# A change to a kernel

A Trainium2 kernel in raw Bass. Each change is traced through the code before it is run; then its result is given, and at the end why.

## The inputs

From the reference program:

~~~python
kernel_name = 'mk_cond_seq_d2_seqx_r8_4e81e3'
~~~

The reference program's inputs, by name, type and shape:

~~~text
x: float32 [2, 512, 144]
cond_1152: float32 [2, 144]
L0_cond_w_adaln: float32 [144, 864]
L0_cond_b_adaln: float32 [864]
L0_cond_w_qkv: float32 [144, 432]
L0_cond_b_qkv: float32 [432]
L0_cond_w_proj: float32 [144, 144]
L0_cond_b_proj: float32 [144]
L0_cond_w_gate: float32 [144, 4]
L0_cond_w1: float32 [4, 144, 576]
L0_cond_b1: float32 [4, 576]
L0_cond_w2: float32 [4, 576, 144]
L0_cond_b2: float32 [4, 144]
L1_cond_w_qkv: float32 [144, 432]
L1_cond_b_qkv: float32 [432]
L1_cond_w_proj: float32 [144, 144]
L1_cond_b_proj: float32 [144]
L1_cond_w_fc1: float32 [144, 576]
L1_cond_b_fc1: float32 [576]
L1_cond_w_fc2: float32 [576, 144]
L1_cond_b_fc2: float32 [144]
L1_cond_w_ada: float32 [144, 864]
L1_cond_b_ada: float32 [864]
~~~

## The kernel

This version passes the check below. Parts that the changes do not touch are left out, as marked.

~~~python
from contextlib import ExitStack
import concourse.bass as bass
from concourse import mybir
F32 = mybir.dt.float32
BF16 = mybir.dt.bfloat16
I32 = mybir.dt.int32
ALU = mybir.AluOpType
ACT = mybir.ActivationFunctionType
AX = mybir.AxisListType
P = 128
B, N, C = 2, 512, 144
NT = N // P
NH, HD = 16, 9
CR = C - P
E, HID = 4, 4 * C
CH = E * HID // P
E2 = E // 2
CHH = CH // 2
CH1 = -(-HID // P)
QKV = 3 + NT // 2
L = 2
EPS = 1e-6
SCALE = HD ** -0.5
PARTS = 3
PAIRS = PARTS * PARTS * HD
MROW = PAIRS
MPARTS = 2
SROWS = MROW + MPARTS
G = 4
HG = NH // G
UNIT_LEAD = 6
OW = 32
STACK = {0: ((0, 2), (16, 1), (32, 0)), 1: ((49, 1), (65, 0)), 2: ((82, 0),)}
BIAS_ROWS = (48, 81, 98)
ROWS = 99
MASK1, MASK2 = 49, 82
WCOLS = {}
_at = 0
for _name, _n in (("qkv0", 3 * C), ("proj0", C), ("gate", E), ("w1", E * HID),
                  ("qkv1", 3 * C), ("proj1", C), ("fc1", HID)):
    WCOLS[_name] = (_at, _n)
    _at += _n
WN = _at
def schedule():
    s = [("ada", 0, 0), ("ln", 0, 0), ("ada", 0, 1), ("ada", 0, 2), ("turn", 0, 0, "a"), ("ada", 1, 0),
         ("ln", 0, 1), ("qkv", 0, 0, 0, QKV), ("ada", 1, 1), ("ada", 1, 2), ("turn", 0, 1, "a"), ("qkv", 0, 1, 0, QKV)]
    s += [("max", 0, u) for u in range(UNIT_LEAD)]
    for l in range(L):
        n0 = B * l
        after = {(4, 3): [("osplit", l, 0)], (5, 0): [("turn", l, 0, "a")], (5, 2): [("proj", l, 0), ("ln", l, 2)],
                 (7, 0): [("turn", l, 0, "b")]}
        if l == 0:
            after[7, 1] = [("gate", 0)]
        else:
            after[0, 3] = [("turn", l, 1, "a")]
            after[1, 0] = [("qkv", l, 1, 0, 1)]
            after[1, 1] = [("qkv", l, 1, 1, 2)]
            after[1, 2] = [("qkv", l, 1, 2, 3)]
            after[1, 3] = [("qkv", l, 1, 3, QKV)]
        for g in range(B * HG):
            for k in range(NT):
                s += [("slot", n0, g, k)] + after.get((g, k), [])
        s += [("tail", n0, 0), ("tail", n0, 1), ("tail", n0, 2), ("osplit", l, 1)]
        if l == 0:
            s += [("fc1", 0, 0, 0, CHH), ("turn", 0, 1, "a"), ("fc2", 0, 0, 0, 2), ("proj", 0, 1), ("ln", 0, 3),
                  ("fc2", 0, 0, 2, NT), ("fc1", 0, 1, 0, CHH), ("turn", 0, 1, "b"), ("fc2", 0, 1, 0, 2),
                  ("gate", 1), ("fc2", 0, 1, 2, NT)]
            s += [("ln", 1, 0), ("fc1", 1, 0, 0, CHH), ("turn", 1, 0, "a"), ("fc2", 1, 0, 0, 2),
                  ("qkv", 1, 0, 0, QKV), ("fc2", 1, 0, 2, NT), ("fc1", 1, 1, 0, 5), ("max", B, 0),
                  ("fc1", 1, 1, 5, 7), ("max", B, 1), ("fc1", 1, 1, 7, CHH)]
            for j in range(NT):
                s += [("max", B, 2 + j), ("fc2", 1, 1, j, j + 1)]
            s += [("ln", 1, 1)]
        else:
            s += [("mlp1", 0, 0, 0, 1), ("turn", 1, 1, "a"), ("proj", 1, 1), ("ln", 1, 3), ("mlp1", 0, 0, 1, CH1),
                  ("mlp2", 0), ("turn", 1, 1, "b"), ("mlp1", 1, 0, 0, CH1), ("mlp2", 1)]
    return s
SCHED = schedule()
LATE0, LATE1 = 10, 6
PIECES = (((0, G), (G, 2 * G), (2 * G, NH)), tuple((h, h + G) for h in range(0, NH, G)))
PIECES_AT = (((0, 1), (0, 3), (1, 1), (1, 3)), ((2, 0), (2, 1), (2, 3), (3, 1)))
def pieces_after(stage):
    if stage[0] == "qkv" and stage[2] == 0 and stage[4] == QKV:
        return [(B * stage[1], piece) for piece in range(len(PIECES[0]))]
    if stage[0] == "slot" and stage[2:] in PIECES_AT[stage[1] // B]:
        return [(stage[1] + 1, PIECES_AT[stage[1] // B].index(stage[2:]))]
    return []
def unit_of(stage):
    u = stage[2] if stage[0] == "max" else NT * stage[2] + stage[3] + UNIT_LEAD if stage[0] == "slot" else None
    return u if u is not None and u < B * NH else None
def tiles_of(stage):
    return stage[3:5] if stage[0] == "max" and len(stage) > 3 else (0, NT)
def turns_pair(stage):
    if stage[0] not in ("max", "slot") or tiles_of(stage)[1] < NT:
        return None
    u = stage[2] if stage[0] == "max" else NT * stage[2] + stage[3] + UNIT_LEAD
    return (NH * stage[1] + u) // 2 - 1 if u % 2 == 0 and 2 <= u <= B * NH else None
def m_landed(pair):
    return (pair % 4, 16 * (pair // 4 + 1)) if 2 * pair < NH else (pair % 4, 16 * ((pair - NH // 2) // 4 + 1))
def finishes(stage):
    if stage[0] == "slot" and stage[2]:
        return stage[2] - 1, stage[3]
    if stage[0] == "tail":
        return B * HG - 1, stage[2]
    return None, None
def banks_used(stage):
    kind, s, t = stage[0], 0, 0
    if kind == "ada":
        t = B if stage[1:] == (0, 0) else 1
    elif kind == "turn":
        t = 2
    elif kind == "qkv":
        t = stage[4] - stage[3]
    elif kind == "proj":
        s = NT // 2
    elif kind == "gate":
        s = 1
    elif kind in ("fc1", "mlp1"):
        t = stage[4] - stage[3]
    elif kind == "fc2":
        s = E2 * (stage[4] - stage[3])
    elif kind == "mlp2":
        s = NT
    if kind == "slot":
        t += G
    u = unit_of(stage)
    if u is not None:
        s += tiles_of(stage)[1] - tiles_of(stage)[0]
    if turns_pair(stage) is not None:
        t += 1
    if finishes(stage)[1] == 2:
        s += 1
    return s, t
S_AT, T_AT = [0], [0]
# ... lines 135 to 138 left out
WHERE = {}
for _i, _stage in enumerate(SCHED):
    WHERE[_stage] = _i
PAIR_STAGE = [i for i, stage in enumerate(SCHED) if turns_pair(stage) is not None]
def pair_turned(pair):
    return T_AT[PAIR_STAGE[pair] + 1]
def tile_used(i):
    _, l, b, buf = SCHED[i]
    if buf == "b":
        return max(j for j, s in enumerate(SCHED)
                   if j > i and (s[:2] == ("fc1" if l == 0 else "mlp1", b)))
    first = min(j for j, s in enumerate(SCHED) if j > i and s[0] in ("qkv", "proj"))
    return max(j for j, s in enumerate(SCHED) if s[:3] == SCHED[first][:3])
BACK_STAGE = [i for i, stage in enumerate(SCHED) if finishes(stage)[1] == 2]
def turned_back(gn):
    return S_AT[BACK_STAGE[gn] + 1]
def scores_ended(n):
    n0, b = n - n % B, n % B
    return T_AT[WHERE[("slot", n0, HG * (b + 1) - 1, NT - 1)]] + G
def hidden_parts(e):
    lo, parts = (e % E2) * HID, []
    while lo < (e % E2 + 1) * HID:
        hi = min((lo // P + 1) * P, (e % E2 + 1) * HID)
        parts.append((lo // P, lo % P, lo % P + hi - lo))
        lo = hi
    return parts
def added_before(i):
    same = [j for j in range(i) if SCHED[j][0] == "fc2" and SCHED[j][1] == SCHED[i][1] and
            SCHED[j][3] < SCHED[i][4] and SCHED[i][3] < SCHED[j][4]]
    return same[-1] + 1 if same else i
def turned_at(i):
    kind, b = SCHED[i][0], SCHED[i][2 if SCHED[i][0] in ("qkv", "proj") else 1]
    buf = "a" if kind in ("qkv", "proj") else "b"
    return T_AT[max(j for j in range(i) if SCHED[j][0] == "turn" and SCHED[j][2:] == (b, buf)) + 1]
def hidden_made(i, c):
    for j in range(i - 1, -1, -1):
        if SCHED[j][0] in ("fc1", "mlp1") and SCHED[j][3] <= c < SCHED[j][4]:
            return T_AT[j] + c - SCHED[j][3] + 1
def build(nc, t, out):
    ctx = ExitStack()
    with ctx:
        def sb(name, shape, dt=F32):
            return ctx.enter_context(nc.sbuf_tensor(name, shape, dt))
        def sem(name):
            return ctx.enter_context(nc.semaphore(name))
        banks = [ctx.enter_context(nc.psum_tensor(f"bank{i}", [P, 512], F32)) for i in range(8)]
        S_BANKS, T_BANKS, O_BANKS = banks[0:3], banks[3:6], banks[6:8]
        NS, NTB = len(S_BANKS), len(T_BANKS)
        qk_dram = nc.dram_tensor("qk_parts", (B * L, 2, PARTS, HD * NH, N), BF16, kind="Internal").ap()
        mod_dram = nc.dram_tensor("modulation", (L, 3, B, 2, C), F32, kind="Internal").ap()
# ... lines 189 to 193 left out
        before = sb("before", [P, E, E])
        wqkv = [sb(f"wqkv{l}", [P, 3 * C]) for l in range(L)]
# ... lines 196 to 203 left out
        wstk = sb("wstk", [ROWS, WN], BF16)
# ... lines 205 to 214 left out
        mod = [sb(f"mod{l}", [P, B, 6, C]) for l in range(L)]
        x = sb("x", [P, B, NT, C])
        hN = sb("hN", [P, NT, C])
        stN = sb("stN", [P, NT, 100], BF16)
        rest = sb("rest", [P, NT, CR])
        oN = [sb(f"oN{b}", [P, NT, C]) for b in range(B)]
        hT = {"a": [sb("hTa", [P, N])] * B, "b": [sb(f"hTb{b}", [P, N]) for b in range(B)]}
        hS = {"a": [sb("hSa", [ROWS, N], BF16)] * B, "b": [sb(f"hSb{b}", [ROWS, N], BF16) for b in range(B)]}
        Qs = [sb(f"Qs{b}", [P, NH, N], BF16) for b in range(B)]
        Ks = [sb(f"Ks{b}", [P, NH, N], BF16) for b in range(B)]
        Va = [sb(f"Va{b}", [P, NT, NH, OW]) for b in range(B)]
        prob = sb("prob", [P, 2 * G * N])
        probs = prob[:, :].rearrange("p (k g n) -> p k g n", k=2, g=G)
        oT = sb("oT", [P, 2, N])
        nmax = sb("nmax", [P, 2, 2 * NT])
        mpart = sb("mpart", [P, 2, MPARTS, 2 * NT], BF16)
        mT = sb("mT", [MPARTS * 2 * NT, 2, P], BF16)
        rec = sb("rec", [P, NT, G])
        big = sb("big", [P, CHH * N])
        hmid = big[:, :].rearrange("p (c n) -> p c n", n=N)
        wraw = big[0:ROWS, 0:WN]
# ... lines 236 to 259 left out
        ld_c = sem("ld_c")
        ld_ada = [sem(f"ld_ada{l}") for l in range(L)]
        ld_qkv = sem("ld_qkv")
        ld_raw = [sem("ld_raw0"), sem("ld_raw1")]
        ld_w = [sem(f"ld_w{l}") for l in range(L)]
        c_ready = sem("c_ready")
        ones_ready = sem("ones_ready")
        ones_in = sem("ones_in")
        v_ready = [sem(f"v_ready{b}") for b in range(B)]
        s_full, s_free = sem("s_full"), sem("s_free")
        t_full, t_free = sem("t_full"), sem("t_free")
        silu_exp = sem("silu_exp")
        silu_done = sem("silu_done")
# ... lines 273 to 284 left out
        m_in = [sem(f"m_in{i}") for i in range(4)]
# ... lines 286 to 296 left out
        def _(sp):
            def row(v):
                return v.rearrange("(a n) -> a n", a=1)
# ... lines 300 to 328 left out
            for i, stage in enumerate(SCHED):
# ... lines 330 to 341 left out
                for n, piece in pieces_after(stage):
                    b, parts = n % B, qk_dram[n]
                    sp.wait_ge(qk_out[n], 4 * 16)
                    if n >= B:
                        sp.wait_ge(t_full, scores_ended(n - B))
                    lo, hi = PIECES[b][piece]
                    cols, done = slice(lo * N, hi * N), qk_in[n][piece]
                    src = parts[1].rearrange("j (d h) n -> d j (h n)", h=NH)[:, :, cols]
                    for i_ in range(PARTS):
                        r = HD * PARTS * i_
                        sp.dma_start(Ks[b][r:r + HD * PARTS, lo:hi, :], src).then_inc(done, 16)
                    src = parts[0].rearrange("i (d h) n -> (i d) (h n)", h=NH)[:, cols]
                    for j in range(PARTS):
                        sp.dma_start(Qs[b][j:PAIRS:PARTS, lo:hi, :], src).then_inc(done, 16)
                if stage[0] == "ada" and stage[1:] != (0, 0):
                    _, l, part = stage
                    sp.wait_ge(t_free, T_AT[i + 1])
                    sp.dma_start(mod_dram[l, part], mod_row[l, part]).then_inc(mod_out, 16)
                if stage == ("max", 0, UNIT_LEAD - 1):
                    sp.wait_ge(mod_out, 16 * (3 * L - 1))
                if stage[0] == "slot" and late:
                    done, place, source = late.pop(0)
                    sp.dma_start(place, source).then_inc(done, 16)
                pair = turns_pair(stage)
                if pair is not None and 2 * pair < NH:
                    n, h = 2 * pair // NH, 2 * pair % NH
                    sp.wait_ge(t_free, T_AT[i + 1])
                    sp.dma_start(Qs[n % B][MROW:SROWS, h:h + 2, :], mT[:, pair % 2, :]).then_inc(m_in[pair % 4], 16)
        @block.gpsimd
        def _(pool):
            G_ = nc.gpsimd
# ... lines 373 to 394 left out
            def link(ins):
                step[0] += 1
                ins.then_inc(pool_step, 1)
                pool.wait_ge(pool_step, step[0])
            def split_weights(a, n):
                raw, stk = wraw[:, a:a + n], wstk[:, a:a + n]
                link(G_.tensor_copy(stk, raw))
                link(G_.tensor_scalar(stk, stk, mask1[0:ROWS, 0:1], 0.0, ALU.mult, ALU.add))
                link(G_.tensor_tensor(raw, raw, stk, ALU.add))
                link(G_.tensor_copy(stk, raw))
                link(G_.tensor_scalar(stk, stk, mask2[0:ROWS, 0:1], 0.0, ALU.mult, ALU.add))
                return G_.tensor_tensor(stk, raw, stk, ALU.add)
# ... lines 407 to 445 left out
        def _(dve):
            V = nc.vector
            step = [0]
            def signal(ins):
                step[0] += 1
                ins.then_inc(dve_step, 1)
                return step[0]
            def link(ins):
                dve.wait_ge(dve_step, signal(ins))
            def take(at):
                dve.wait_ge(s_full, at + 1)
                return S_BANKS[at % NS]
            turn_stages = [i for i, stage in enumerate(SCHED) if stage[0] == "turn"]
            prepared = [0]
            def natural_free():
                if prepared[0]:
                    dve.wait_ge(t_full, T_AT[turn_stages[prepared[0] - 1] + 1])
                prepared[0] += 1
# ... lines 464 to 481 left out
            def heads_innermost(l):
                a = WCOLS[f"qkv{l}"][0]
                for src, dst in ((wqkv[l][:, :], wqk[l][:, :]), (wstk[:, a:a + 3 * C], wqk_stk[l][:, :])):
                    for w in range(2):
                        ins = V.tensor_copy(dst[:, w * P:(w + 1) * P].rearrange("p (d h) -> p d h", h=NH),
                                      src[:, w * C:(w + 1) * C].rearrange("p (h d) -> p d h", d=HD)[:, 0:HD - 1, :])
                    ins = V.tensor_copy(dst[:, 2 * P:2 * C], src[:, HD - 1:2 * C:HD])
                ins.then_inc(w_ready, 1)
            def norm(bs, l, b, shift, scale, amid=True):
                for c in range(B)[bs]:
                    for k in range(NT):
                        ins = V.bn_stats(stats[:, c, k, :], x[:, c, k, :])
                done = signal(ins)
                yield
                dve.wait_ge(dve_step, done)
                for c in range(B)[bs]:
                    for k in range(NT):
                        ins = V.bn_aggr(mv[:, c, k, :], stats[:, c, k, :])
                done = signal(ins)
                yield
                dve.wait_ge(dve_step, done)
                natural_free()
                def centre(tiles):
                    for k in tiles:
                        ins = V.scalar_tensor_tensor(hN[:, k, :], x[:, b, k, :], mv[:, b, k, 0:1],
                                                     mod[l][:, b, scale, :], ALU.subtract, ALU.mult)
                    return ins
                done = signal(V.tensor_scalar(var[:, bs, :], mv[:, bs, :, 1], EPS, None, ALU.add))
                yield
                dve.wait_ge(dve_step, done)
                r, bits = rs[:, bs, :], rs[:, bs, :].bitcast(I32)
                done = signal(V.tensor_single_scalar(bits, var[:, bs, :].bitcast(I32), 1, ALU.arith_shift_right))
                yield
                dve.wait_ge(dve_step, done)
                done = signal(V.tensor_scalar(bits, bits, -1.0, float(0x5F3759DF), ALU.mult, ALU.add))
                yield
                dve.wait_ge(dve_step, done)
                for newton in range(3):
                    if amid:
                        centre([newton])
                    done = signal(V.tensor_tensor(nw[:, bs, 0, :], r, r, ALU.mult))
                    yield
                    dve.wait_ge(dve_step, done)
                    if amid and newton == 1:
                        centre([3])
                    done = signal(V.scalar_tensor_tensor(nw[:, bs, 1, :], nw[:, bs, 0, :], -0.5, var[:, bs, :],
                                                         ALU.mult, ALU.mult))
                    yield
                    dve.wait_ge(dve_step, done)
                    done = signal(V.scalar_tensor_tensor(r, nw[:, bs, 1, :], 1.5, r, ALU.add, ALU.mult))
                    yield
                    dve.wait_ge(dve_step, done)
                if not amid:
                    dve.wait_ge(t_free, T_AT[WHERE[("ada", 0, 0)] + 1])
                    done = signal(centre(range(NT)))
                    yield
                    dve.wait_ge(dve_step, done)
                yield from norm_end(l, b, shift)
            def norm_end(l, b, shift):
                for k in range(NT):
                    ins = V.scalar_tensor_tensor(hN[:, k, :], hN[:, k, :], rs[:, b, k:k + 1], mod[l][:, b, shift, :],
                                                 ALU.mult, ALU.add)
                done = signal(ins)
                yield
                dve.wait_ge(dve_step, done)
                yield from split_stack(hN[:, :, P:C])
            def norm_again(l, b, shift, scale):
                natural_free()
                for k in range(NT):
                    ins = V.scalar_tensor_tensor(hN[:, k, :], x[:, b, k, :], mv[:, b, k, 0:1], mod[l][:, b, scale, :],
                                                 ALU.subtract, ALU.mult)
                done = signal(ins)
                yield
                dve.wait_ge(dve_step, done)
                yield from norm_end(l, b, shift)
            beside = []
            def advance():
                while beside:
                    if next(beside[0], "ended") != "ended":
                        return
                    beside.pop(0)
            def finish():
                while beside:
                    advance()
            def split_max_first(pair, s_at):
                if pair >= 2:
                    dve.wait_ge(t_full, pair_turned(pair - 2))
                dve.wait_ge(s_free, s_at)
                V.tensor_copy(mpart[:, pair % 2, 0, :], nmax[:, pair % 2, :]).then_inc(m_first, 1)
            def split_max_second(pair):
                dve.wait_ge(m_first, pair + 1)
                V.tensor_tensor(mpart[:, pair % 2, 1, :], nmax[:, pair % 2, :], mpart[:, pair % 2, 0, :],
                                ALU.subtract).then_inc(m_split, 1)
            def gate_rows(l, b, gate, tiles):
                return mod[l][:, b, gate, :].unsqueeze(1).to_broadcast([P, tiles, C])
            def split_chunk(n, c, copied):
                rows = (P, P, 2 * NH)[c]
                f, q = qkf[n][0:rows, c, :], qkp[n]
                dve.wait_ge(t_free, copied)
                done = signal(V.tensor_tensor(f, f, q[0:rows, c, 0, :], ALU.subtract))
                yield
                dve.wait_ge(dve_step, done)
                done = signal(V.tensor_copy(q[0:rows, c, 1, :], f))
                yield
                dve.wait_ge(dve_step, done)
                V.tensor_tensor(q[0:rows, c, 2, :], f, q[0:rows, c, 1, :], ALU.subtract).then_inc(qk_split, 1)
            def add_experts(b):
                done = signal(V.tensor_tensor(y[:, :, :], y[:, :, :], gate_rows(0, b, 5, NT), ALU.mult))
                yield
                dve.wait_ge(dve_step, done)
                done = signal(V.tensor_tensor(x[:, b], x[:, b], y[:, :, :], ALU.add))
                yield
                dve.wait_ge(dve_step, done)
            def add_mlp(b, read):
                dve.wait_ge(s_free, read)
                done = signal(V.tensor_tensor(y[:, :, :], y[:, :, :], gate_rows(1, b, 5, NT), ALU.mult))
                yield
                dve.wait_ge(dve_step, done)
                V.tensor_tensor(x[:, b], x[:, b], y[:, :, :], ALU.add).then_inc(x_ready, 1)
            V.memset(onesb, 1.0).then_inc(ones_ready, 1)
            for r in BIAS_ROWS:
                V.memset(stN[:, :, r:r + 1], 1.0)
            V.memset(ones[:, :], 1.0)
            V.memset(siluBr[:, :, :], 1.0)
            link(V.memset(Va[0][:, :, :, :], 0.0))
            V.memset(Va[0][:, :, :, HD:HD + 1], 1.0).then_inc(v_ready[0], 1)
            for i, stage in enumerate(SCHED):
                kind, s_at = stage[0], S_AT[i]
                if kind == "ada":
                    if stage[1:] == (0, 0):
# ... lines 612 to 637 left out
                elif kind == "turn":
                    finish()
                    if prepared[0] == 1:
                        dve.wait_ge(ld_qkv, 16)
                        dve.wait_ge(w_split, 1)
                        heads_innermost(0)
                elif kind == "qkv":
                    _, l, b, first, last = stage
                    n = B * l + b
                    chunks = [c for c in range(3) if first <= c < last]
                    if n == B * L - 1:
                        for c in chunks:
                            beside.append(split_chunk(n, c, T_AT[i] + c - first + 1))
                        continue
                    finish()
                    chunks = [split_chunk(n, c, T_AT[i] + c + 1) for c in chunks]
                    for part in range(PARTS):
# ... lines 655 to 748 left out
                if u is not None:
                    pair, odd = (NH * stage[1] + u) // 2, u % 2
                    half = pair % 2
                    for k in range(*tiles_of(stage)):
                        bank = take(s_at + k - tiles_of(stage)[0])
                        V.tensor_reduce(nmax[:, half, odd * NT + k:odd * NT + k + 1], bank[:, :], AX.X, ALU.max,
                                        negate=True).then_inc(s_free, 1)
                        if k == 0 and not odd and u:
                            split_max_first(pair - 1, s_at)
                        elif k == 1 and not odd and u:
                            split_max_second(pair - 1)
                        else:
                            advance()
                            if stage[1] and u < B * NH // 2:
                                advance()
                if turns_pair(stage) is not None and u is None:
                    split_max_first(turns_pair(stage), s_at)
                    split_max_second(turns_pair(stage))
                g, k = finishes(stage)
                if k == 1 and kind == "tail":
                    gn = HG * stage[1] + g
                    dve.wait_ge(p_used, NT * (gn + 1))
                    dve.wait_ge(s_full, turned_back(gn - 2))
                    V.tensor_copy(oT[:, gn % 2, :], O_BANKS[gn % 2][:, :]).then_inc(o_copied, 1)
                if k == 2:
                    b, hg = g // HG, g % HG
# ... lines 775 to 778 left out
                    V.tensor_tensor(dst, o[:, :, :, 0:HD], rec[:, :, :].unsqueeze(3).to_broadcast([P, NT, G, HD]),
                                    ALU.mult).then_inc(s_free, 1)
                    dve.wait_ge(s_free, at + 1)
        @block.scalar
        def _(act):
            A = nc.scalar
            last_use = {}
            def take(at):
                act.wait_ge(t_full, at + 1)
                return T_BANKS[at % NTB]
# ... lines 789 to 796 left out
            for i, stage in enumerate(SCHED):
# ... lines 798 to 828 left out
                elif kind == "qkv":
# ... lines 830 to 837 left out
                    if n == B + 1 and first == 0:
                        act.wait_ge(s_full, S_AT[WHERE[("fc2", 1, 1, NT - 1, NT)] + 1])
                    for c in range(first, last):
                        bank = take(t_at + c - first)
                        if c < 3:
                            rows = (P, P, 2 * NH)[c]
                            A.activation(qkf[n][0:rows, c, :], bank[0:rows, :], ACT.Copy)
                            A.activation(qkp[n][0:rows, c, 0, :], bank[0:rows, :], ACT.Copy).then_inc(t_free, 1)
                            continue
                        if c == 3 and n < B:
                            act.wait_ge(v_ready[n], 1)
                        elif c == 3:
                            act.wait_ge(p_used, NT * HG * (n - 1))
                        k = c - 3
                        A.activation(Va[b][:, 2 * k:2 * k + 2, :, 0:HD],
                                     bank[:, 0:2 * C].rearrange("p (t h d) -> p t h d", t=2, d=HD),
                                     ACT.Copy).then_inc(t_free, 1)
                elif kind == "gate":
                    b = stage[1]
                    act.wait_ge(logit_ready, b + 1)
                    if b:
                        act.wait_ge(cw_ready, b)
                    A.activation(gex[:, :, :], lg[:, :, :], ACT.Exp).then_inc(gate_exp, 1)
                elif kind in ("fc1", "mlp1"):
                    lo, hi = stage[3:5]
                    prev = [j for j in range(i) if SCHED[j][0] in ("fc2", "mlp2")]
                    if prev and lo == 0:
                        act.wait_ge(s_full, S_AT[prev[-1] + 1])
                    if stage[:2] == ("mlp1", 0) and lo == 0:
                        act.wait_ge(qk_out[B * L - 1], 4 * 16)
                    if kind == "fc1" and stage[1:] == (0, 0, 0, CHH):
                        act.wait_ge(w_split, 4)
                    for c in range(lo, hi):
                        rows = P if kind == "fc1" else min(P, HID - c * P)
                        bank = take(t_at + c - lo)
                        A.activation(hmid[0:rows, c, :], bank[0:rows, :], ACT.Gelu_apprx_tanh).then_inc(t_free, 1)
                if kind == "slot":
                    _, n0, g, k = stage
                    done = NT * (HG * n0 + g) + k
                    if g == 0 and k == 0:
                        act.wait_ge(qk_out[n0], 4 * 16)
                    for j in range(G):
                        bank = take(t_at + j)
                        if done >= 2 and j == 0:
                            act.wait_ge(p_used, done - 1)
                        A.activation(probs[:, k % 2, j, :], bank[:, :], ACT.Exp, scale=SCALE).then_inc(t_free, 1)
                pair = turns_pair(stage)
                if pair is not None:
                    if pair >= 2:
                        at, count = m_landed(pair - 2)
                        act.wait_ge((m_in if 2 * (pair - 2) < NH else m_pool)[at], count)
                    bank = take(T_AT[i + 1] - 1)
                    A.activation(mT[:, pair % 2, :], bank[0:MPARTS * 2 * NT, 0:P // 2].bitcast(BF16), ACT.Copy)\
                        .then_inc(t_free, 1)
                g, k = finishes(stage)
                if k == 1 and kind == "slot":
                    gn = HG * stage[1] + g
                    act.wait_ge(p_used, NT * (gn + 1))
                    if gn >= 2:
                        act.wait_ge(s_full, turned_back(gn - 2))
                    A.activation(oT[:, gn % 2, :], O_BANKS[gn % 2][:, :], ACT.Copy).then_inc(o_copied, 1)
            for n, (b, tiles) in enumerate(((0, slice(0, NT)), (1, slice(0, NT // 2)), (1, slice(NT // 2, NT)))):
                act.wait_ge(x_ready, n + 1)
                act.dma_start(out[b].rearrange("(t p) c -> p t c", p=P)[:, tiles, :],
                              x[:, b, tiles, :]).then_inc(stored, 16)
            act.wait_ge(stored, 16 * 3)
        @block.tensor
        def _(pe):
            M = nc.tensor
            turns = [0]
            from_attention = set()
            def fill_s(at):
                if at >= NS:
                    pe.wait_ge(s_free, at - NS + 1)
                return S_BANKS[at % NS]
            def fill_t(at):
                if at >= NTB:
                    pe.wait_ge(t_free, at - NTB + 1)
                return T_BANKS[at % NTB]
            def stacked(name, lo, hi):
                a, _ = WCOLS[name]
                return wstk[:, a + lo:a + hi]
            def second(n0, g, k):
                gn = HG * n0 + g
                b, h0 = g // HG, G * (g % HG)
                if k == 0 and gn >= 2:
                    pe.wait_ge(o_copied, gn - 1)
                pe.wait_ge(t_free, T_AT[WHERE[("slot", n0, g, k)]] + G)
                for j in range(G):
                    ins = M.matmul(O_BANKS[gn % 2][OW * j:OW * (j + 1), :], Va[b][:, k, h0 + j, :],
                                   probs[:, k % 2, j, :], start=(k == 0), stop=(k == NT - 1), skip_group_check=True)
                ins.then_inc(p_used, 1)
            for i, stage in enumerate(SCHED):
# ... lines 931 to 961 left out
                elif kind == "qkv":
# ... lines 963 to 966 left out
                    pe.wait_ge(w_ready, 1 + l)
                    pe.wait_ge(*((ld_qkv, 16) if l == 0 else (ld_w[1], 16 * LATE1)))
                    for c, lo, cols in ((0, 0, P), (1, P, P), (2, 2 * P, 2 * NH)):
                        if first <= c < last:
                            bank = fill_t(t_at + c - first)
                            M.matmul(bank[0:cols, :], wqk[l][:, lo:lo + cols], h[:, :], start=True, stop=False)
                            pe.wait_ge(t_free, turned)
                            M.matmul(bank[0:cols, :], wqk_stk[l][:, lo:lo + cols], s[:, :],
                                     start=False, stop=True).then_inc(t_full, 1)
                    for k2 in range(max(first - 3, 0), last - 3):
                        bank = fill_t(t_at + 3 + k2 - first)
                        for k in range(2):
                            at = slice((2 * k2 + k) * P, (2 * k2 + k + 1) * P)
                            M.matmul(bank[:, k * C:(k + 1) * C], h[:, at], wqkv[l][:, 2 * C:3 * C],
                                     start=True, stop=False)
                            ins = M.matmul(bank[:, k * C:(k + 1) * C], s[:, at], stacked(f"qkv{l}", 2 * C, 3 * C),
                                           start=False, stop=True)
                        ins.then_inc(t_full, 1)
                elif kind == "proj":
                    _, l, b = stage
                    h, s = hT["a"][b], hS["a"][b]
                    turned = turned_at(i)
                    pe.wait_ge(t_free, turned - 1)
                    pe.wait_ge(w_split, 2 if l == 0 else 4)
                    pe.wait_ge(ld_w[l], 16 * (LATE1 if l else LATE0))
                    for k2 in range(NT // 2):
                        bank = fill_s(s_at + k2)
                        for k in range(2):
                            at = slice((2 * k2 + k) * P, (2 * k2 + k + 1) * P)
                            M.matmul(bank[:, k * C:(k + 1) * C], h[:, at], wproj[l][:, :], start=True, stop=False)
                            if k2 == 0 and k == 0:
                                pe.wait_ge(t_free, turned)
                            ins = M.matmul(bank[:, k * C:(k + 1) * C], s[:, at], stacked(f"proj{l}", 0, C),
                                           start=False, stop=True)
                        ins.then_inc(s_full, 1)
                elif kind == "gate":
                    b = stage[1]
# ... lines 1004 to 1043 left out
                elif kind == "mlp2":
                    for k in range(NT):
                        bank = fill_s(s_at + k)
                        for c in range(CH1):
                            rows = min(P, HID - c * P)
                            if k == 0:
                                pe.wait_ge(t_free, hidden_made(i, c))
                            ins = M.matmul(bank[:, 0:C], hmid[0:rows, c, k * P:(k + 1) * P], wfc2[0:rows, c, :],
                                           start=(c == 0), stop=(c == CH1 - 1))
                        ins.then_inc(s_full, 1)
                u = unit_of(stage)
                first, last = tiles_of(stage)
                for k4 in range(NT):
                    if u is not None and first <= k4 < last:
                        n, h_ = stage[1] + u // NH, u % NH
                        b = n % B
                        for piece, (lo, _) in enumerate(PIECES[b]):
                            if k4 == 0 and h_ == lo:
                                pe.wait_ge(qk_in[n][piece], 16 * 2 * PARTS)
                        bank = fill_s(s_at + k4 - first)
                        M.matmul(bank[:, :], Qs[b][0:MROW, h_, k4 * P:(k4 + 1) * P], Ks[b][0:MROW, h_, :],
                                 start=True, stop=True).then_inc(s_full, 1)
                    if kind == "slot":
                        _, n0, g, k = stage
                        b, h0 = g // HG, G * (g % HG)
                        if n0 == 0 and g == 0 and k == 0 and k4 == 0:
                            pe.wait_ge(ones_in, 16 * B)
                        if k == 0 and k4 % 2 == 0:
                            pair = (NH * n0 + G * g + k4) // 2
                            at, count = m_landed(pair)
                            pe.wait_ge((m_in if 2 * pair < NH else m_pool)[at], count)
                        bank = fill_t(t_at + k4)
                        M.matmul(bank[:, :], Ks[b][0:SROWS, h0 + k4, k * P:(k + 1) * P], Qs[b][0:SROWS, h0 + k4, :],
                                 start=True, stop=True).then_inc(t_full, 1)
                if kind == "slot" and (g or k):
                    second(n0, *((g, k - 1) if k else (g - 1, NT - 1)))
# ... lines 1080 to 1095 left out
def kernel(**inputs):
# ... lines 1097 to 1102 left out
    for name, value in inputs.items():
        a = _np.ascontiguousarray(value)
        arrays[f"in_{name}_dram"] = a
        args[name] = nc.dram_tensor(f"in_{name}_dram", a.shape, _mybir.dt.from_np(a.dtype),
                                    kind="ExternalInput").ap()
    out = nc.dram_tensor("out_0_dram", (B, N, C), F32, kind="ExternalOutput").ap()
# ... lines 1109 to 1112 left out
~~~

## The check

Each version is built for the chip and then run in the instruction-level simulator with its race detector on. The run must end, and the outputs must be finite and agree with the reference within bounds. A version can fail by a data race, a semaphore race, a deadlock, NaN or inf, wrong values, a read of memory that it has not written, or a refusal by the build. The simulator fills memory that was never written with NaN and refuses most reads of bytes that still belong to an earlier tile. The race detector takes semaphore waits and drains, with what follows from them, as order. Queue order serves between TensorE's matmuls and transposes, except in the row-tile case below; on another engine it does not order a compute instruction's write after an earlier compute instruction's read, whatever the distance. It also counts as data races, when nothing orders them, two engines on one PSUM bank and 32-partition quadrant, reads included; two matmuls from different row tiles of one tiling mode into one bank and quadrant; and two Pool instructions in which different Q7 cores both read or both write the same 16 partitions, the cores being counted from each operand's start partition. A wait on an engine's compute instruction covers its earlier compute instructions. Most reads of SBUF or PSUM bytes last written under another tensor's name are refused, padding included.

## Change 1, to the kernel above

~~~diff
--- before.py
+++ after.py
@@ -43,20 +43,25 @@
 WN = _at
 def schedule():
     s = [("ada", 0, 0), ("ln", 0, 0), ("ada", 0, 1), ("ada", 0, 2), ("turn", 0, 0, "a"), ("ada", 1, 0),
-         ("ln", 0, 1), ("qkv", 0, 0, 0, QKV), ("ada", 1, 1), ("ada", 1, 2), ("turn", 0, 1, "a"), ("qkv", 0, 1, 0, QKV)]
-    s += [("max", 0, u) for u in range(UNIT_LEAD)]
+         ("ln", 0, 1), ("qkv", 0, 0, 0, 3), ("early", 0), ("qkv", 0, 0, 3, QKV), ("emax", 0, 0), ("early", 1),
+         ("emax", 0, 1), ("turn", 0, 1, "a"), ("emax", 0, 2), ("ada", 1, 1), ("emax", 0, 3), ("mturn", 0), ("mturn", 1)]
+    s += [("emax", 1, 0), ("ada", 1, 2)] + [("emax", 1, k) for k in range(1, NT)]
     for l in range(L):
         n0 = B * l
         after = {(4, 3): [("osplit", l, 0)], (5, 0): [("turn", l, 0, "a")], (5, 2): [("proj", l, 0), ("ln", l, 2)],
                  (7, 0): [("turn", l, 0, "b")]}
         if l == 0:
             after[7, 1] = [("gate", 0)]
+            after[0, 0] = [("qkv", l, 1, 0, 1)]
+            after[0, 1] = [("qkv", l, 1, 1, 2)]
+            after[0, 2] = [("qkv", l, 1, 2, 3)]
+            after[0, 3] = [("qkv", l, 1, 3, QKV)]
         else:
-            after[0, 3] = [("turn", l, 1, "a")]
-            after[1, 0] = [("qkv", l, 1, 0, 1)]
-            after[1, 1] = [("qkv", l, 1, 1, 2)]
-            after[1, 2] = [("qkv", l, 1, 2, 3)]
-            after[1, 3] = [("qkv", l, 1, 3, QKV)]
+            after[0, 2] = [("turn", l, 1, "a")]
+            after[0, 3] = [("qkv", l, 1, 0, 1)]
+            after[1, 0] = [("qkv", l, 1, 1, 2)]
+            after[1, 1] = [("qkv", l, 1, 2, 3)]
+            after[1, 2] = [("qkv", l, 1, 3, QKV)]
         for g in range(B * HG):
             for k in range(NT):
                 s += [("slot", n0, g, k)] + after.get((g, k), [])
@@ -65,8 +70,8 @@
             s += [("fc1", 0, 0, 0, CHH), ("turn", 0, 1, "a"), ("fc2", 0, 0, 0, 2), ("proj", 0, 1), ("ln", 0, 3),
                   ("fc2", 0, 0, 2, NT), ("fc1", 0, 1, 0, CHH), ("turn", 0, 1, "b"), ("fc2", 0, 1, 0, 2),
                   ("gate", 1), ("fc2", 0, 1, 2, NT)]
-            s += [("ln", 1, 0), ("fc1", 1, 0, 0, CHH), ("turn", 1, 0, "a"), ("fc2", 1, 0, 0, 2),
-                  ("qkv", 1, 0, 0, QKV), ("fc2", 1, 0, 2, NT), ("fc1", 1, 1, 0, 5), ("max", B, 0),
+            s += [("ln", 1, 0), ("fc1", 1, 0, 0, CHH - 1), ("turn", 1, 0, "a"), ("fc1", 1, 0, CHH - 1, CHH),
+                  ("qkv", 1, 0, 0, QKV), ("fc2", 1, 0, 0, NT), ("fc1", 1, 1, 0, 5), ("max", B, 0),
                   ("fc1", 1, 1, 5, 7), ("max", B, 1), ("fc1", 1, 1, 7, CHH)]
             for j in range(NT):
                 s += [("max", B, 2 + j), ("fc2", 1, 1, j, j + 1)]
@@ -78,9 +83,10 @@
 SCHED = schedule()
 LATE0, LATE1 = 10, 6
 PIECES = (((0, G), (G, 2 * G), (2 * G, NH)), tuple((h, h + G) for h in range(0, NH, G)))
-PIECES_AT = (((0, 1), (0, 3), (1, 1), (1, 3)), ((2, 0), (2, 1), (2, 3), (3, 1)))
+PIECES_AT = (((1, 1), (1, 3), (2, 1), (2, 3)), ((1, 3), (2, 0), (2, 2), (3, 0)))
+EARLY = 6
 def pieces_after(stage):
-    if stage[0] == "qkv" and stage[2] == 0 and stage[4] == QKV:
+    if stage[0] == "qkv" and stage[2] == 0 and stage[3] == 0:
         return [(B * stage[1], piece) for piece in range(len(PIECES[0]))]
     if stage[0] == "slot" and stage[2:] in PIECES_AT[stage[1] // B]:
         return [(stage[1] + 1, PIECES_AT[stage[1] // B].index(stage[2:]))]
@@ -91,6 +97,8 @@
 def tiles_of(stage):
     return stage[3:5] if stage[0] == "max" and len(stage) > 3 else (0, NT)
 def turns_pair(stage):
+    if stage[0] == "mturn":
+        return stage[1]
     if stage[0] not in ("max", "slot") or tiles_of(stage)[1] < NT:
         return None
     u = stage[2] if stage[0] == "max" else NT * stage[2] + stage[3] + UNIT_LEAD
@@ -103,6 +111,8 @@
     if stage[0] == "tail":
         return B * HG - 1, stage[2]
     return None, None
+def early_heads(group):
+    return range(G * group, min(G * (group + 1), EARLY))
 def banks_used(stage):
     kind, s, t = stage[0], 0, 0
     if kind == "ada":
@@ -111,6 +121,10 @@
         t = 2
     elif kind == "qkv":
         t = stage[4] - stage[3]
+    elif kind == "early":
+        t = 2
+    elif kind == "emax":
+        s = len(early_heads(stage[1]))
     elif kind == "proj":
         s = NT // 2
     elif kind == "gate":
@@ -218,7 +232,8 @@
         stN = sb("stN", [P, NT, 100], BF16)
         rest = sb("rest", [P, NT, CR])
         oN = [sb(f"oN{b}", [P, NT, C]) for b in range(B)]
-        hT = {"a": [sb("hTa", [P, N])] * B, "b": [sb(f"hTb{b}", [P, N]) for b in range(B)]}
+        hTb = sb("hTb", [P, B, N])
+        hT = {"a": [sb("hTa", [P, N])] * B, "b": [hTb[:, b, :] for b in range(B)]}
         hS = {"a": [sb("hSa", [ROWS, N], BF16)] * B, "b": [sb(f"hSb{b}", [ROWS, N], BF16) for b in range(B)]}
         Qs = [sb(f"Qs{b}", [P, NH, N], BF16) for b in range(B)]
         Ks = [sb(f"Ks{b}", [P, NH, N], BF16) for b in range(B)]
@@ -226,6 +241,10 @@
         prob = sb("prob", [P, 2 * G * N])
         probs = prob[:, :].rearrange("p (k g n) -> p k g n", k=2, g=G)
         oT = sb("oT", [P, 2, N])
+        wearly = sb("wearly", [P, 2, 2, P])
+        wearly_stk = Qs[1][:, :, :].rearrange("p h n -> p (h n)")[0:ROWS, NH * N - 4 * P:NH * N]\
+            .rearrange("p (s w c) -> p s w c", s=2, w=2)
+        qk_early = (oT, hTb)
         nmax = sb("nmax", [P, 2, 2 * NT])
         mpart = sb("mpart", [P, 2, MPARTS, 2 * NT], BF16)
         mT = sb("mT", [MPARTS * 2 * NT, 2, P], BF16)
@@ -263,6 +282,7 @@
         ld_raw = [sem("ld_raw0"), sem("ld_raw1")]
         ld_w = [sem(f"ld_w{l}") for l in range(L)]
         c_ready = sem("c_ready")
+        early_ready = sem("early_ready")
         ones_ready = sem("ones_ready")
         ones_in = sem("ones_in")
         v_ready = [sem(f"v_ready{b}") for b in range(B)]
@@ -357,13 +377,13 @@
                     _, l, part = stage
                     sp.wait_ge(t_free, T_AT[i + 1])
                     sp.dma_start(mod_dram[l, part], mod_row[l, part]).then_inc(mod_out, 16)
-                if stage == ("max", 0, UNIT_LEAD - 1):
+                if stage == ("emax", 1, NT - 1):
                     sp.wait_ge(mod_out, 16 * (3 * L - 1))
                 if stage[0] == "slot" and late:
                     done, place, source = late.pop(0)
                     sp.dma_start(place, source).then_inc(done, 16)
                 pair = turns_pair(stage)
-                if pair is not None and 2 * pair < NH:
+                if pair is not None and 2 * pair < NH and stage[0] != "mturn":
                     n, h = 2 * pair // NH, 2 * pair % NH
                     sp.wait_ge(t_free, T_AT[i + 1])
                     sp.dma_start(Qs[n % B][MROW:SROWS, h:h + 2, :], mT[:, pair % 2, :]).then_inc(m_in[pair % 4], 16)
@@ -487,6 +507,14 @@
                                       src[:, w * C:(w + 1) * C].rearrange("p (h d) -> p d h", d=HD)[:, 0:HD - 1, :])
                     ins = V.tensor_copy(dst[:, 2 * P:2 * C], src[:, HD - 1:2 * C:HD])
                 ins.then_inc(w_ready, 1)
+            def heads_early():
+                a = WCOLS["qkv0"][0]
+                for src, dst in ((wqkv[0][:, :], wearly), (wstk[:, a:a + 3 * C], wearly_stk)):
+                    for w in range(2):
+                        ins = V.tensor_copy(dst[:, :, w, :].rearrange("p s (j r) -> p s j r", j=G)[:, :, :, 0:HD],
+                                            src[:, w * C:w * C + 2 * G * HD]
+                                            .rearrange("p (s j d) -> p s j d", j=G, d=HD))
+                ins.then_inc(early_ready, 1)
             def norm(bs, l, b, shift, scale, amid=True):
                 for c in range(B)[bs]:
                     for k in range(NT):
@@ -602,6 +630,8 @@
             for r in BIAS_ROWS:
                 V.memset(stN[:, :, r:r + 1], 1.0)
             V.memset(ones[:, :], 1.0)
+            V.memset(wearly[:, :, :, :], 0.0)
+            V.memset(wearly_stk[:, :, :, :], 0.0)
             V.memset(siluBr[:, :, :], 1.0)
             link(V.memset(Va[0][:, :, :, :], 0.0))
             V.memset(Va[0][:, :, :, HD:HD + 1], 1.0).then_inc(v_ready[0], 1)
@@ -641,11 +671,18 @@
                         dve.wait_ge(ld_qkv, 16)
                         dve.wait_ge(w_split, 1)
                         heads_innermost(0)
+                        heads_early()
+                elif kind == "emax":
+                    _, group, k = stage
+                    for h in early_heads(group):
+                        bank = take(s_at + h - G * group)
+                        V.tensor_reduce(nmax[:, h // 2 % 2, h % 2 * NT + k:h % 2 * NT + k + 1], bank[:, :], AX.X,
+                                        ALU.max, negate=True).then_inc(s_free, 1)
                 elif kind == "qkv":
                     _, l, b, first, last = stage
                     n = B * l + b
                     chunks = [c for c in range(3) if first <= c < last]
-                    if n == B * L - 1:
+                    if b:
                         for c in chunks:
                             beside.append(split_chunk(n, c, T_AT[i] + c - first + 1))
                         continue
@@ -759,7 +796,8 @@
                             split_max_second(pair - 1)
                         else:
                             advance()
-                            if stage[1] and u < B * NH // 2:
+                            if u < B * NH // 2:
+                                advance()
                                 advance()
                 if turns_pair(stage) is not None and u is None:
                     split_max_first(turns_pair(stage), s_at)
@@ -852,6 +890,10 @@
                         A.activation(Va[b][:, 2 * k:2 * k + 2, :, 0:HD],
                                      bank[:, 0:2 * C].rearrange("p (t h d) -> p t h d", t=2, d=HD),
                                      ACT.Copy).then_inc(t_free, 1)
+                elif kind == "early":
+                    for w in range(2):
+                        bank = take(t_at + w)
+                        A.activation(qk_early[stage[1]][:, w, :], bank[:, :], ACT.Copy).then_inc(t_free, 1)
                 elif kind == "gate":
                     b = stage[1]
                     act.wait_ge(logit_ready, b + 1)
@@ -889,6 +931,10 @@
                     bank = take(T_AT[i + 1] - 1)
                     A.activation(mT[:, pair % 2, :], bank[0:MPARTS * 2 * NT, 0:P // 2].bitcast(BF16), ACT.Copy)\
                         .then_inc(t_free, 1)
+                    if kind == "mturn":
+                        act.wait_ge(t_free, T_AT[i + 1])
+                        act.dma_start(Qs[0][MROW:SROWS, 2 * pair:2 * pair + 2, :], mT[:, pair % 2, :])\
+                            .then_inc(m_in[pair % 4], 16)
                 g, k = finishes(stage)
                 if k == 1 and kind == "slot":
                     gn = HG * stage[1] + g
@@ -982,6 +1028,23 @@
                             ins = M.matmul(bank[:, k * C:(k + 1) * C], s[:, at], stacked(f"qkv{l}", 2 * C, 3 * C),
                                            start=False, stop=True)
                         ins.then_inc(t_full, 1)
+                elif kind == "early":
+                    pe.wait_ge(early_ready, 1)
+                    pe.wait_ge(t_free, turned_at(WHERE[("qkv", 0, 0, 0, 3)]))
+                    for w in range(2):
+                        bank = fill_t(t_at + w)
+                        M.matmul(bank[:, :], wearly[:, stage[1], w, :], hT["a"][0][:, :], start=True, stop=False)
+                        M.matmul(bank[:, :], wearly_stk[:, stage[1], w, :], hS["a"][0][:, :], start=False, stop=True)\
+                            .then_inc(t_full, 1)
+                elif kind == "emax":
+                    _, group, k = stage
+                    pe.wait_ge(t_free, T_AT[WHERE[("early", group)] + 1])
+                    qk = qk_early[group]
+                    for h in early_heads(group):
+                        j = h - G * group
+                        rows = slice(P // G * j, P // G * j + HD)
+                        M.matmul(fill_s(s_at + j)[:, :], qk[rows, 0, k * P:(k + 1) * P], qk[rows, 1, :],
+                                 start=True, stop=True).then_inc(s_full, 1)
                 elif kind == "proj":
                     _, l, b = stage
                     h, s = hT["a"][b], hS["a"][b]
~~~

### Trace

1. The hunks, in diff order.
 - `schedule()`: `qkv 0 0` is split in two. `early`, `emax` and `mturn` replace six layer-0 `max` stages. `qkv 0 1` moves into slots (0,0)–(0,3), layer 1's `qkv 1 1` moves one slot earlier, and layer-0 `fc1`/`fc2` for sample 1 are regrouped.
 - `PIECES_AT` and `pieces_after` change when SP loads Qs/Ks; `EARLY = 6` is new.
 - `turns_pair`, `early_heads` and `banks_used` count banks for the new kinds.
 - Buffers: `hTb` becomes one tensor, `wearly` is new, `wearly_stk` is a view of Qs[1], and `qk_early = (oT, hTb)`. The semaphore `early_ready` is new.
 - SP: the `mod_out` wait moves to `emax 1 3`, and `mturn` DMAs are excluded.
 - DVE: `heads_early`, two memsets, `emax` reductions, `if b:` for splits, and more `advance()` calls.
 - ACT: `early` copies and the `mturn` DMA.
 - PE: `early` and `emax` matmuls.

2. Bank counts. `early` takes 2 T banks, one per `w`. `emax` takes 4 S banks in group 0 and 2 in group 1 (heads 4 and 5). `mturn` takes one T bank, because `turns_pair` returns `stage[1]`. PE fills `s_at + j` with one `s_full` each, and DVE takes `s_at + h - G * group` with one `s_free` each. Total S before slot (0,0): 4·4 + 4·2 = 24, as in six units of four. The counts agree.

3. Does `wearly_stk` overlap live Qs[1] data? Columns 7680 to 8192 of 8192 are head 15, rows 0–98. The first later writer is piece 3 of n=1 at slot (2,3), behind `sp.wait_ge(qk_out[n], 4 * 16)` with n=1. That data comes from splits fed by `qkv 0 1` matmuls, which PE issues after both `early` stages; a wait on those covers the earlier reads. Max rows for heads 14 and 15 come later still. Both names belong to the tensor Qs1, so no foreign-name read arises.

4. Are the padded weights initialised? Both memsets precede `link(V.memset(Va[0]...))`, whose DVE wait covers them before `heads_early` writes. Source columns are `2*G*HD = 72`, viewed as 2×4×9. The destination is 2×4×32 cut to 0:9. Shapes match, and the other columns are zero. `heads_early` follows `w_split` and `ld_qkv` at the first turn (`prepared[0] == 1`), and PE waits `early_ready`.

5. Is hTa overwritten before `early 1` reads it? `tile_used` for the first turn ends at `qkv 0 0 3 QKV`, one stage before `early 1`. ACT, however, handles `early 1` before `turn 0 1 a`, and its `take(t_at + w)` for w=1 needs the last `t_full` of `early 1`. The write of hTa is therefore after the reads if ACT is its writer; the turn body is left out, but a writer draining the turn's bank waits on a later PE instruction anyway.

6. The `emax` operands. `rows = slice(32*j, 32*j + 9)` gives starts 0, 32, 64, 96. The Trainium skill's TensorE tiling page names all four as legal row tile positions. Both operands use the same rows, fp32, and output is 128×512 in one bank. ACT wrote all 128 rows of oT and hTb, so nothing unwritten is read.

7. Row tiles in one bank. Group 0, k=0 uses banks 0, 1, 2, 0. Head 3 has at=3 and waits `s_free >= 1`, the reduction of head 0 that itself waited `s_full`. At k=1, at=4 waits `s_free >= 2`. The same rotation runs through at=23, and the first unit matmul (at=24) waits 22. Every reuse goes through DVE, so no two row tiles meet in one bank.

8. Can `s_full` increments from different row tiles reach DVE out of order? Up to three are in flight. The Trainium skill's TensorE page states MATMULs start and end in program order, also for packed tiles, and the check says a wait on an engine's compute instruction covers its earlier compute instructions. Value at+1 then names one matmul. How the detector treats row-tile increments is the one soft point here.

9. `nmax` reuse. Heads 0 and 1 use half 0, heads 2 and 3 half 1, heads 4 and 5 half 0 again. Before `emax 1 0` writes half 0, `mturn 1` has `dve.wait_ge(m_first, 2)`, whose incrementer follows the last read by pair 0. Slot (0,0) writes half 1 for unit 6; its `s_full` follows PE's wait on `s_free >= 22`, reductions issued after pair 1's split. Both are ordered.

10. Max rows. ACT sends pairs 0 and 1 after `act.wait_ge(t_free, T_AT[i + 1])` into `m_in[0]` and `m_in[1]`. Pair 4 also uses `m_in[0]`, from SP. Before copying pair 2, ACT waits `m_in[0] >= 16`, and pair 4's copy is later on ACT with SP waiting on its `t_free`. The two increments cannot mix. PE at slot (0,0) waits 16 on each.

11. A deadlock through SP? At slot (1,1) SP blocks on `qk_out[1]`. Pair 4 was sent at (1,0); pair 5 is sent at (1,2), and PE needs it only at slot (2,0). Chunks 0, 1, 2 join `beside` after slots (0,0), (0,1), (0,2). A chunk needs three `next` calls; slot (0,1), unit 7, has 12 advances, and slot (0,2), unit 8, has 6. All splits end by slot (0,3), needing nothing SP holds. Units for sample 1 begin at u=16, slot (2,2), after piece 0.

12. oT and hTb reuse. ACT writes oT at slot (1,1) after `p_used >= 4`, a PE increment later than all `emax`. hTb is next written at `turn 0 0 b`, far later. Whether other names alias these, or `qkf[1]`/`qkp[1]` alias something now live during slots, is in left-out lines. The slot guard `qk_out[n0]` names only n=0 and n=2, and the earlier form with n=1 just before slots had no guard for n=1 there, which argues against `prob`.

13. Remaining places. `mod_out` waits for 80, that is five DMAs; `ada 1 2` precedes `emax 1 3`. `fc1 1 0` at 0–8 and 8–9 covers nine chunks, and `hidden_made` finds either stage before `fc2`. Layer-1 pieces for sample 1 begin at (1,3); chunk 2 is queued after (1,1) and splits during (1,2). `wearly` adds 2048 bytes per partition; the total cannot be formed from the printed lines.

14. Weighing. No printed line yields a certain fault. The riskiest new access is the row-tiled `emax` matmul into rotating S banks, closed by `pe.wait_ge(s_free, at - NS + 1)`. The later split of sample 1 against unseen aliases, and the detector's view of row-tile increments, remain as residual risk. The forecast is a pass.

Verdict before the run: it passes the check (chance of passing: 69 in 100).

### Result

The version failed with a data race.

~~~text
RaceCondition: Single-core race (core 0)
READ(Ks0) without proper synchronization with prior op WRITE(Ks0) that updates qk_in0_1 to 16, but this READ only waited on qk_in0_1 >= 0. The prior op is SDMA packets on HWDGE queue of SP (qSPDynamicHW) engines 0,1,2,3,4,5,6,7,8 (#22 on engine 0).
Prior Instruction I-83 :  SP DMACopy wait:S[qk_out0]>=64 out=[dt.bfloat16@Ks0_set+2048:[[8192, 27], [1, 1], [1, 2048]]] in=[dt.bfloat16@qk_parts_set+223232:[[8192, 9], [73728, 3], [1, 2048]]] queue=qSPDynamicHW mode=Copy oob_is_err=True cce_op=AluOpType.bypass single_packet=False ant_dge_precooked=False  update:S[qk_in0_1]+=16
Current Instruction I-3231 :  PE Matmult wait:S[s_free]>=22 out=[dt.float32@bank0_set:[[512, 128], [1, 512]]] in=[dt.bfloat16@Ks0_set+3072:[[8192, 81], [1, 512]], dt.bfloat16@Qs0_set+3072:[[8192, 81], [1, 128]]] start_tensor_calc=True stop_tensor_calc=True tile_size=(128, 128) tile_position=(0, 0)  update:S[s_full]++1
~~~

## Trying a fix

The message pairs SP's I-83, which loads Ks0 from element 2048 (head 4, 512 columns each) and raises `qk_in0_1`, with PE's I-3231, which reads Ks0 and Qs0 at 3072: head 6. I-3231's `s_free >= 22` belongs to at=24, the first unit matmul of slot (0,0), u=6. PE waits for a piece only at `h_ == lo`. Sample 0's pieces begin at heads 0, 4 and 8; replacing the first six layer-0 `max` stages with `emax` removed u=0 and u=4, so pieces 0 and 1 are never awaited. Slot (0,0)'s score matmuls likewise read heads 0–3 without piece 0. A repair can await both pieces in full before unit 6. The existing guard precedes all these readers; waiting earlier would needlessly tie `emax` to the loads.

~~~diff
--- before.py
+++ after.py
@@ -1122,5 +1122,5 @@
                         b = n % B
                         for piece, (lo, _) in enumerate(PIECES[b]):
-                            if k4 == 0 and h_ == lo:
+                            if k4 == 0 and (h_ == lo or n == 0 and h_ == EARLY and lo < EARLY):
                                 pe.wait_ge(qk_in[n][piece], 16 * 2 * PARTS)
                         bank = fill_s(s_at + k4 - first)
~~~

At n=0, head 6, tile 0, PE now waits for 96 on pieces 0 and 1, covering their three Ks and three Qs loads before the unit and score matmuls. Head 8 still awaits piece 2; sample 1 and layer 1 keep their starts. SP issues both pieces before the slots, needing only `qk_out[0]`, so no deadlock is apparent. No buffer or bank count changes. The remaining risk is a fault hidden later, chiefly sample 1's deferred splits against aliases in left-out lines. Chance of passing: 80 in 100.

The patched version passed the check.

The run confirms that the waits on pieces 0 and 1 were all this check lacked; the deferred splits of sample 1 raised nothing in it, and the patched version was not run on a chip. The patch cures the fault. `emax` still does not wait for the loads, and no part of the change is lost. The score matmuls on heads 0–3 are closed by the same line, and no other printed place needs mending.

## Why change 1 failed

An order that hangs on an index test goes when that index is no longer visited, unless something else, such as another wait or a drain, gives it. Before the change, units 0 and 4 made these waits in the `max` stages, ahead of the slots. `emax` reads only `qk_early`, so it makes none.

A chip could be harmed: by the Trainium skill's DMA page, only the full completion count shows that the data has landed (not run).

The trace in hindsight. Step 7 reached the very instruction, "the first unit matmul (at=24) waits 22", but followed only its bank. It never asked which wait covers `Ks[b][0:MROW, h_, :]`.

Step 2 likewise counted the six removed units for their 24 banks and did not list the waits that left with them. Step 11 checked piece order for sample 1 alone and did not ask whether sample 0's pieces had landed. Step 10 covered the max rows through `m_in`, which says nothing about rows 0 to 80 of Qs0 and Ks0. Step 5 has a small slip without bearing on the result: `qkv 0 0 3 QKV` is two stages before `early 1`, with `emax 0 0` between them.

Setting `UNIT_LEAD = 6` beside the `PIECES` starts 0, 4, 8 would have shown it: with heads 0 to 5 gone from the unit path, `h_ == lo` first holds at 8. Step 14's "No printed line yields a certain fault" is therefore false. The row-tile doubt it ranked highest is not what the message reports, and the patched version keeps those `emax` matmuls.

To carry over. When stages are removed from a schedule, list the semaphore waits that fired only at their indices (here `h_ == lo`), and check that each remaining instruction that relied on one of them is still ordered after what it awaited, for instance by another wait or a drain, or by what follows from them.
